# Filler matmuls on the tensor engine in attention-loop slots 24 to 31 and 41 to 50 of every batch but the last

A Trainium2 kernel in raw Bass, reviewed for correctness before it was run.

## The reference

~~~python
import numpy as np
import jax
import jax.numpy as jnp
def _softmax(x, axis=-1):
    return jax.nn.softmax(x, axis=axis)
def _gelu(x):
    return jax.nn.gelu(x, approximate=True)
def _silu(x):
    return jax.nn.silu(x)
def _sigmoid(x):
    return jax.nn.sigmoid(x)
def _layernorm(x, axis=-1, eps=1e-05):
    m = jnp.mean(x, axis=axis, keepdims=True)
    v = jnp.var(x, axis=axis, keepdims=True)
    return (x - m) / jnp.sqrt(v + eps)
def _scatter_add(tgt, idx, src, axis=0):
    return tgt.at[idx].add(src)
def _segment_sum(src, seg, n):
    return jax.ops.segment_sum(src, seg, n)
kernel_name = 'mk_audio_tower_d1_tok_audfeat1024_r4_675259'
def setup_inputs(seed: int=0):
    np.random.seed(seed)
    _w = jnp.asarray
    def _rec_inputs():
        import jax
        import jax.numpy as jnp
        _rk = jax.random.key(seed)
        x = -0.000124254 + 0.999853 * jax.random.normal(jax.random.fold_in(_rk, 1), (8, 750, 256), jnp.float32)
        return x
    x = _rec_inputs()
    def _L0_tok_setup():
        import jax, jax.numpy as jnp
        import numpy as np
        CONTEXT = (-3, 0, 3)
        SUBSAMPLING = 1
        FEAT_DIM = 256
        OUT_DIM = 256
        key = jax.random.key(seed)
        k1, k2, k3 = jax.random.split(key, 3)
        mb, t = (32, 250)
        x = jax.random.normal(k1, (mb, t, FEAT_DIM), dtype=jnp.float32)
        in_dim = FEAT_DIM * len(CONTEXT)
        scale = 1.0 / np.sqrt(in_dim)
        W = jax.random.uniform(k2, (OUT_DIM, in_dim), dtype=jnp.float32, minval=-scale, maxval=scale)
        b = jax.random.uniform(k3, (OUT_DIM,), dtype=jnp.float32, minval=-scale, maxval=scale)
        return {'input': x, 'W': W, 'b': b}
    _L0_tok_all = _L0_tok_setup()
    _L0_tok_in = {k: v for k, v in _L0_tok_all.items() if k in ('W', 'b')}
    del _L0_tok_all
    def _L0_attn_setup():
        import math
        import jax, jax.numpy as jnp
        import numpy as np
        N_EMBD = 256
        N_HEAD = 16
        key = jax.random.key(seed)
        ks = jax.random.split(key, 6)
        C = N_EMBD
        scale = 1.0 / math.sqrt(C)
        x = jax.random.normal(ks[0], (2, 512, C), dtype=jnp.float32)
        Wk = jax.random.normal(ks[1], (C, C), dtype=jnp.float32) * scale
        Wq = jax.random.normal(ks[2], (C, C), dtype=jnp.float32) * scale
        Wv = jax.random.normal(ks[3], (C, C), dtype=jnp.float32) * scale
        Wp = jax.random.normal(ks[4], (C, C), dtype=jnp.float32) * scale
        bp = jax.random.normal(ks[5], (C,), dtype=jnp.float32) * scale
        return {'x': x, 'Wk': Wk, 'Wq': Wq, 'Wv': Wv, 'Wp': Wp, 'bp': bp}
    _L0_attn_all = _L0_attn_setup()
    _L0_attn_in = {k: v for k, v in _L0_attn_all.items() if k in ('Wk', 'Wq', 'Wv', 'Wp', 'bp')}
    del _L0_attn_all
    def _L0_ffn_setup():
        import jax, jax.numpy as jnp
        import numpy as np
        B, S, D, H, E, K = (4, 512, 256, 1024, 4, 2)
        key = jax.random.key(seed)
        ks = jax.random.split(key, 7)
        s1 = 1.0 / np.sqrt(D)
        s2 = 1.0 / np.sqrt(H)
        return {'x': jax.random.normal(ks[0], (B, S, D), jnp.float32), 'w1': jax.random.uniform(ks[1], (E, D, H), jnp.float32, -s1, s1), 'b1': jax.random.uniform(ks[2], (E, H), jnp.float32, -s1, s1), 'w2': jax.random.uniform(ks[3], (E, H, D), jnp.float32, -s2, s2), 'b2': jax.random.uniform(ks[4], (E, D), jnp.float32, -s2, s2), 'wr': jax.random.uniform(ks[5], (D, E), jnp.float32, -s1, s1), 'br': jax.random.uniform(ks[6], (E,), jnp.float32, -s1, s1)}
    _L0_ffn_all = _L0_ffn_setup()
    _L0_ffn_in = {k: v for k, v in _L0_ffn_all.items() if k in ('w1', 'b1', 'w2', 'b2', 'wr', 'br')}
    del _L0_ffn_all
    return {'x': x, 'L0_tok_W': _L0_tok_in['W'], 'L0_tok_b': _L0_tok_in['b'], 'L0_attn_Wk': _L0_attn_in['Wk'], 'L0_attn_Wq': _L0_attn_in['Wq'], 'L0_attn_Wv': _L0_attn_in['Wv'], 'L0_attn_Wp': _L0_attn_in['Wp'], 'L0_attn_bp': _L0_attn_in['bp'], 'L0_ffn_w1': _L0_ffn_in['w1'], 'L0_ffn_b1': _L0_ffn_in['b1'], 'L0_ffn_w2': _L0_ffn_in['w2'], 'L0_ffn_b2': _L0_ffn_in['b2'], 'L0_ffn_wr': _L0_ffn_in['wr'], 'L0_ffn_br': _L0_ffn_in['br']}
def reference(x, L0_tok_W, L0_tok_b, L0_attn_Wk, L0_attn_Wq, L0_attn_Wv, L0_attn_Wp, L0_attn_bp, L0_ffn_w1, L0_ffn_b1, L0_ffn_w2, L0_ffn_b2, L0_ffn_wr, L0_ffn_br):
    import jax
    import jax.numpy as jnp
    def _L0_tok_ref(input, W, b):
        import jax, jax.numpy as jnp
        import numpy as np
        CONTEXT = (-3, 0, 3)
        SUBSAMPLING = 1
        FEAT_DIM = 256
        OUT_DIM = 256
        mb, t, d = input.shape
        offsets = [c - CONTEXT[0] for c in CONTEXT]
        width = CONTEXT[-1] - CONTEXT[0]
        t_out = (t - width - 1) // SUBSAMPLING + 1
        x = jnp.concatenate([input[:, o:o + (t_out - 1) * SUBSAMPLING + 1:SUBSAMPLING, :] for o in offsets], axis=-1)
        return jnp.einsum('btd,od->bto', x, W) + b
    def _L0_attn_ref(x, Wk, Wq, Wv, Wp, bp):
        import math
        import jax, jax.numpy as jnp
        import numpy as np
        N_EMBD = 256
        N_HEAD = 16
        B, T, C = x.shape
        H = N_HEAD
        D = C // H
        def heads(W):
            return (x @ W.T).reshape(B, T, H, D).transpose(0, 2, 1, 3)
        k = heads(Wk)
        q = heads(Wq)
        v = heads(Wv)
        att = jnp.einsum('bhqd,bhkd->bhqk', q, k) / math.sqrt(D)
        causal = jnp.tril(jnp.ones((T, T), dtype=bool))
        att = jnp.where(causal, att, -jnp.inf)
        att = jax.nn.softmax(att, axis=-1)
        y = jnp.einsum('bhqk,bhkd->bhqd', att, v)
        y = y.transpose(0, 2, 1, 3).reshape(B, T, C)
        return y @ Wp.T + bp
    def _L0_ffn_ref(x, w1, b1, w2, b2, wr, br):
        import jax, jax.numpy as jnp
        import numpy as np
        B, S, D, H, E, K = (4, 512, 256, 1024, 4, 2)
        Bx, Sx, Dx = x.shape
        xf = x.reshape(-1, Dx)
        logits = xf @ wr + br
        topk_vals, topk_idx = jax.lax.top_k(logits, K)
        gates = jax.nn.softmax(topk_vals, axis=-1)
        h = jax.nn.gelu(jnp.einsum('nd,edh->enh', xf, w1) + b1[:, None, :], approximate=False)
        y = jnp.einsum('enh,ehd->end', h, w2) + b2[:, None, :]
        c = jnp.einsum('eh,ehd->ed', jax.nn.gelu(b1, approximate=False), w2) + b2
        c_sum = c.sum(axis=0)
        yt = jnp.transpose(y, (1, 0, 2))
        y_sel = jnp.take_along_axis(yt, topk_idx[:, :, None], axis=1)
        c_sel = c[topk_idx]
        out = jnp.einsum('nk,nkd->nd', gates, y_sel - c_sel + c_sum[None, None, :])
        return out.reshape(Bx, Sx, Dx)
    h = _L0_tok_ref(x, L0_tok_W, L0_tok_b)
    h = h + _L0_attn_ref(_layernorm(h, axis=-1), L0_attn_Wk, L0_attn_Wq, L0_attn_Wv, L0_attn_Wp, L0_attn_bp)
    h = h + _L0_ffn_ref(_layernorm(h, axis=-1), L0_ffn_w1, L0_ffn_b1, L0_ffn_w2, L0_ffn_b2, L0_ffn_wr, L0_ffn_br)
    return h
_drawn_inputs = setup_inputs
def setup_inputs(seed=0):
    import zlib
    import numpy as np
    out = dict(_drawn_inputs(seed))
    spreads = {}
    factors = {}
    for name, (base, spread) in spreads.items():
        noise = np.random.default_rng([zlib.crc32(name.encode()), seed]).standard_normal(out[name].shape)
        drawn = base * np.exp(spread * noise) if base else spread * noise
        out[name] = jnp.asarray(drawn.astype(out[name].dtype))
    for name, factor in factors.items():
        out[name] = (out[name] * factor).astype(out[name].dtype)
    return out
~~~

## The kernel before

This version passed the check below.

Parts that the change does not touch are left out, as marked.

~~~python
import numpy as np
import concourse.bass as bass
import concourse.mybir as mybir
from contextlib import ExitStack
fp32, fp32r, bf16 = mybir.dt.float32, mybir.dt.float32r, mybir.dt.bfloat16
i32, u32 = mybir.dt.int32, mybir.dt.uint32
ALU = mybir.AluOpType
ACT = mybir.ActivationFunctionType
AX = mybir.AxisListType
NB, T_IN, D = 8, 750, 256
SHIFTS = (0, 3, 6)
T = T_IN - SHIFTS[-1]
NT = 6
TT = T // NT
HALF = T // 2
NH, DH = 16, 16
NG, HG = 4, 4
KC = D // 128
EPS = 1e-5
NEG = -1.0e30
NE, TOP, H = 4, 2, 1024
NM = H // 128
DA = D + NE
XW = D + 8
CAP = NB * T + 384
BIG = 1 << 20
GATE_STEPS, PLACE_STEPS = 15, 11
assert TT * NT == T and TT <= 128 and HALF <= 512
NPART = 3
K_PARTS = (0, 1, 2, 0, 1, 0)
Q_PARTS = (2, 1, 0, 1, 0, 0)
assert sorted(zip(K_PARTS, Q_PARTS)) == [(k, q) for k in range(NPART) for q in range(NPART) if k + q < NPART]
ROWS = DH * len(K_PARTS)
HM = 128 // DH
MX = ([(5, h, 1, s * HALF, HALF) for h in range(HG) for s in range(2)]
      + [(4, h, 1, s * 310, 310) for h in range(HG) for s in range(2)]
      + [(i, h, 1, 0, (i + 1) * TT) for i in (3, 2) for h in range(HG)]
      + [(1, h, 2, 0, 2 * TT) for h in (0, 2)]
      + [(0, 0, 4, 0, TT)])
ST = ([[(0, h, s * HALF, HALF)] for h in range(HG) for s in range(2)]
      + [[(1, h, TT + s * 310, 310)] for h in range(HG) for s in range(2)]
      + [[(2, h, 2 * TT, 4 * TT)] for h in range(HG)]
      + [[(3, h, 3 * TT, 3 * TT), (5, h, 5 * TT, TT)] for h in range(HG)]
      + [[(4, h, 4 * TT, 2 * TT), (4, h + 1, 4 * TT, 2 * TT)] for h in (0, 2)])
NMX, NST = len(MX), len(ST)
MXB, STB, PAB = 2, 2, 2
assert (NG * NMX) % MXB == 0 and (NG * NST) % STB == 0
PV_ORDER = (0, 1, 2, 3, 5, 4)
PV_AFTER = (8, 16, 20, 24, 24, 26)
LEAD = 12
PV_LAG = 4
PB = 3
def part_at(n, t):
    return t if n // 2 % 2 == 0 else NPART - 1 - t
def later(value):
    return not isinstance(value, int) or value > 0
def mx_events(first, last):
    for u in range(first, last):
        yield "mx", u
        g, k = divmod(u, NMX)
        if g and k in (1, 3, 4):
            yield {1: "mx_row", 3: "mx_turn", 4: "mx_neg"}[k], g - 1
def front_events():
    for i in range(NT):
        yield "tok", i
    yield "x_load", 1
    yield "norm", 0
    for i in range(NT):
        yield "xn", i
    for n in range(4):
        yield "turn", n
    for p in range(3):
        yield "bias", p
    yield "h1_store", 0
    for n in range(8):
        yield "qk", n
        if n in (5, 7):
            yield "load_stack", n - 5
            yield "load_stack", n - 4
    yield from mx_events(0, NMX + LEAD)
def pv_events(g):
    for o in range(NT):
        yield NST * g + PV_AFTER[o] + PV_LAG, ("pv", (g, o))
    yield NST * (g + 1) + PV_LAG + 1, ("pv_copy", g)
def body_events(first, last):
    beside = {}
    def put(s, *event):
        beside.setdefault(s, []).append(event)
    for g in range(-1 if not first else 0, NG):
        for s, event in pv_events(g):
            if 0 <= s < NG * NST:
                put(s, *event)
    for i in range(NT):
        put(5 + i, "v", i)
        if not last:
            put(11 + 2 * i, "tok", i)
        if not first:
            put(23 + 2 * i, "proj", i)
    if not first:
        put(6, "fold", -1)
        put(10, "recip", -1)
        put(11, "spread_out", -1)
        put(14, "spread_in", -1)
        put(1, "scale", -2)
        put(20, "scale", -1)
        put(4, "late_stack", 2)
        put(19, "late_stack", NG - 1)
        put(36, "norm2", 0)
        for i, s in enumerate((39, 40, 42, 43, 45, 46)):
            put(s, "scale2", i)
        put(42, "h2_store", 0)
        for p, s in enumerate((48, 49, 51, 52)):
            put(s, "gate", p)
        put(54, "count", 0)
        put(55, "place", 0)
        put(56, "place", 1)
        for i, s in enumerate((58, 61, 64, 67, 71, 74, 78, 81, 84, 88, 91, 95)):
            put(57 + 2 * i if last else s, "scatter", i)
    for g, s in ((0, 45), (1, 60), (2, 86)):
        put(s, "fold", g)
    put(73, "recip", 0)
    put(75, "spread_out", 0)
    put(79, "spread_in", 0)
    for n, (load, split, store) in enumerate(((2, 10, 13), (19, 26, 29), (47, 57, 62), (67, 76, 98))):
        if last:
            load, split, store = ((2, 8, 11), (14, 19, 21), (24, 29, 31), (34, 39, 41))[n]
        put(load, "wload", n)
        put(split, "wsplit", n)
        put(store, "wstore", n)
    if not first:
        put(7, "res_load", -1)
    if last:
        put(64, "res_load", 0)
    if not last:
        for p in range(2 * KC):
            put(2 + 2 * p, "x", p)
        put(22, "norm", 0)
        for i in range(NT):
            put(24 + 2 * i, "xn", i)
        for n, s in enumerate((30, 32, 35, 36)):
            put(s, "turn", n)
        for p, s in enumerate((35, 36, 37)):
            put(s, "bias", p)
        put(53, "h1_store", 0)
        for n in range(4):
            put(38 + 3 * n, "qk", n)
            put(59 + 3 * n, "qk", n + 4)
        put(51, "load_stack", 0)
        put(72, "load_stack", 1)
        put(35, "x_load", 1)
    else:
        for s, kind in ((68, "mx_row"), (70, "mx_turn"), (72, "mx_neg")):
            put(s, kind, NG - 1)
        for m, s in enumerate(W2_SLOT):
            put(s, "w2_load", m)
        put(30, "early_consts", 0)
        put(58, "early_table", 0)
        put(50, "small_load", 0)
        put(74, "early_load", 0)
        put(86, "early_load", 1)
    mx_at = NMX + LEAD
    mx_end = NG * NMX if last else NG * NMX + NMX + LEAD
    for s in range(NG * NST):
        want = min(NMX + LEAD + (s + 1) * NMX // NST, mx_end)
        g, k = divmod(s, NST)
        yield "st", s
        yield from mx_events(mx_at, want)
        mx_at = max(mx_at, want)
        for o in range(NT):
            if PV_AFTER[o] == k + 1:
                yield "mask", (g, o)
        yield from beside.get(s, ())
def bank_in_turn(events):
    held, turning = [], False
    for e in events:
        if turning and e[0] in ("v", "proj", "tok", "turn", "qk", "h1_store", "load_stack", "h2_store",
                                  "norm2", "scale2", "gate", "count", "place", "scatter"):
            held.append(e)
            continue
        yield e
        if e[0] == "mx_turn":
            turning = True
        if e[0] == "mx_neg":
            turning = False
            yield from held
            held = []
HOLDERS = ("tok", "turn", "qk", "v", "proj", "count", "mx_turn")
def bank_table():
    table, used = {}, [0]
    def emit(events, b, a):
        for kind, n in events:
            if kind in HOLDERS:
                table[kind, b, a, n] = used[0] % PAB
                used[0] += 1
    over_batches(None, emit)
    for side, kind, n in ending():
        if side == "tail":
            emit([(kind, n)], NB, NB + 1)
    table["count", NB, NB + 1, 0] = PAB - 1
    return table
def over_batches(eng, emit):
    emit(front_events(), 0, 0)
    for b in range(NB):
        emit(bank_in_turn(body_events(b == 0, b == NB - 1)), b, b + 1)
TILE, TB = 384, 3
NTL = (TOP * NB * T + NE * (TILE - 1)) // TILE
NCH = NE * NM
BEHIND = 2
W1RUN = 2048
L1B, HFB, HPB, XGB = 3, 4, 4, 4
KMAX = -(-NB * T // TILE)
W2_SLOT = (20, 25, 30, 35, 46, 51, 56, 61)
FIRST = 4
assert FIRST <= -(-(TOP * (NB - 1) * T - NE * (TILE - 1)) // TILE) and FIRST <= XGB
def ending():
    for s, (kind, n) in sorted(pv_events(-1)):
        if s >= 0:
            yield "tail", kind, n
    for kind, n in (("fold", -1), ("scale", -2), ("gelu", 0), ("recip", -1), ("spread_out", -1), ("prelude", 0)):
        yield "tail", kind, n
    yield "expert", "const", 0
    yield "expert", "const", 1
    for kind in ("spread_in", "scale"):
        yield "tail", kind, -1
    yield "expert", "feed", 1
    yield "expert", "flip", (0, 0)
    yield "expert", "flip", (0, 1)
    for t in range(NTL):
        for s in range(NM):
            at = t * NM + s
            yield "expert", "l1", at
            for kind, n in BESIDE.get(at, ()):
                yield "tail", kind, n
            if at == 3:
                yield "expert", "sum", 0
            if t and s < BEHIND:
                yield "expert", "l2", at - BEHIND
                if s == BEHIND - 1:
                    yield "expert", "y", t - 1
            if s >= BEHIND:
                yield "expert", "l2", at - BEHIND
            if s == 0:
                yield "expert", "offset", t
                if t:
                    yield "expert", "offs", t - 1
# ... lines 246 to 260 left out
BESIDE = {1: [("proj", i) for i in range(NT)], 2: [("h2_store", 0), ("norm2", 0)],
# ... lines 262 to 266 left out
ACC_AT = (14, 15)
def layer(nc, xT, tokWT, tokW, tokb, wkT, wqT, wvT, wpT, wp, bp, bcols, wr, br, wall, h1_s, qk_s, r_s, out, ws, xs, b1T, b2, base):
    with ExitStack() as es:
        memory = ExitStack()
        def sb(name, shape, dt=fp32):
            return memory.enter_context(nc.sbuf_tensor(name, shape, dt))
        def ps(name, shape):
            return memory.enter_context(nc.psum_tensor(name, shape, fp32))
        def keep(name, shape, dt=fp32):
            return es.enter_context(nc.sbuf_tensor(name, shape, dt))
        def keep_bank(name, shape):
            return es.enter_context(nc.psum_tensor(name, shape, fp32))
# ... lines 279 to 323 left out
        br_row = sb("br_row", [TT, NE])
        earlier = sb("earlier", [TT, TT], bf16)
        every = sb("every", [TT, TT], bf16)
        ones = sb("ones", [128, TT])
        before = sb("before", [TT, NE, NE])
# ... lines 329 to 350 left out
        pvb = ps("pvb", [128, 2, 512])
        pabs = [ps(f"pab{i}", [128, 512]) for i in range(PAB)]
        pab = pabs[0]
        bank_at = bank_table()
        memory.close()
# ... lines 356 to 395 left out
        def sem(name):
            return es.enter_context(nc.semaphore(name))
# ... lines 398 to 438 left out
        TABLE_STEPS, EARLY_STEPS = 17, 16
# ... lines 440 to 565 left out
        def _(pool):
            pool.memset(ones[:, :], 1.0).then_inc(ones_ready, 1)
            pool.wait_ge(ones_ready, 1)
            def emit(events, b, a):
                for kind, n in events:
# ... lines 571 to 629 left out
                    if kind == "early_consts":
# ... lines 631 to 636 left out
                        pool.iota(ecap[:, :], pattern=[[CAP, NE]], base=0, channel_multiplier=0,
                                  allow_small_or_imprecise_dtypes=True).then_inc(consts2, 1)
                        pool.iota(eidx[:, :], pattern=[[1, NE]], base=0, channel_multiplier=0,
                                  allow_small_or_imprecise_dtypes=True).then_inc(consts2, 1)
                        pool.iota(steps[:, :], pattern=[[TILE, KMAX]], base=0, channel_multiplier=0,
                                  allow_small_or_imprecise_dtypes=True).then_inc(consts2, 1)
                        pool.iota(tidx[:, :], pattern=[[1, NTL]], base=0, channel_multiplier=0,
                                  allow_small_or_imprecise_dtypes=True).then_inc(consts2, 1)
                        pool.wait_ge(consts2, 6)
                        pool.affine_select(out=ident2[:, :], in_=ident2[:, :], compare_op=ALU.not_equal, fill=1.0, base=0,
# ... lines 647 to 687 left out
            pool.wait_ge(consts, 5)
            for m, v in ((earlier[:, :], 1.0), (every[:, :], 1.0), (before[:, :, :], 1.0),
                         (restart[:, :, :], 1.0), (xrow[:, :, :], 0.0)):
                pool.memset(m, v).then_inc(route_consts, 1)
            for e in range(NE):
                pool.memset(base[:, e:e + 1], float(e * CAP)).then_inc(route_consts, 1)
            pool.wait_ge(route_consts, 9)
            pool.affine_select(out=earlier[:, :], in_=earlier[:, :], compare_op=ALU.is_gt, fill=0.0, base=0,
                               pattern=[[1, TT]], channel_multiplier=-1).then_inc(route_consts, 1)
            pool.affine_select(out=before[:, :, :], in_=before[:, :, :], compare_op=ALU.is_gt, fill=0.0, base=0,
# ... lines 698 to 714 left out
        def _(act):
# ... lines 716 to 724 left out
            def emit(events, b, a):
                for kind, n in events:
                    held, at = {"place": ("count", 0), "mx_neg": ("mx_turn", n)}.get(kind, (kind, n))
                    if held in HOLDERS:
                        pab = pabs[bank_at[held, b, a, at]]
                    if kind == "st":
                        g, k = divmod(n, NST)
# ... lines 732 to 844 left out
        def _(dve):
# ... lines 846 to 854 left out
            dve.wait_ge(rows_loaded, 16 * 3)
            dve.tensor_copy(projw[:, :, D:DA], pabs[1][:, 24:32].rearrange("p (c e) -> p c e", e=NE)).then_inc(extra_evac, 1)
            dve.tensor_copy(tokb_row[:, D:DA], pabs[1][0:TT, 40:44]).then_inc(extra_evac, 1)
            dve.tensor_copy(bp_row[:, D:DA], pabs[1][0:TT, 44:48]).then_inc(extra_evac, 1)
            dve.tensor_copy(wr_sum[:, :], pabs[1][0:TT, 48:52]).then_inc(extra_evac, 1)
            dve.wait_ge(extra_evac, 5)
            dve.wait_ge(w_top, 3)
# ... lines 862 to 865 left out
            def emit(events, b, a):
                for kind, n in events:
                    held, at = {"place": ("count", 0), "mx_neg": ("mx_turn", n)}.get(kind, (kind, n))
                    if held in HOLDERS:
                        pab = pabs[bank_at[held, b, a, at]]
                    if kind == "tok":
                        dve.wait_ge(tok_full, a * NT + n + 1)
# ... lines 873 to 1097 left out
                        dve.wait_ge(table_step, 10)
                        dve.scalar_tensor_tensor(rows[:, 0:rest_of, :], rows[:, 0:rest_of, :], float(TILE),
                                                 cnt[:, :].unsqueeze(1).broadcast_to(both), ALU.mult, ALU.min).then_inc(table_step, 1)
                        dve.tensor_tensor(mine[:, 0:rest_of, :], owner[:, 0:rest_of].unsqueeze(2).broadcast_to(both),
                                          eidx[:, :].unsqueeze(1).broadcast_to(both), ALU.is_equal).then_inc(table_step, 1)
                        dve.wait_ge(table_step, 12)
                        dve.tensor_tensor(rows[:, 0:rest_of, :], rows[:, 0:rest_of, :], ecap[:, :].unsqueeze(1).broadcast_to(both),
                                          ALU.add).then_inc(table_step, 1)
                        dve.wait_ge(table_step, 13)
                        dve.tensor_tensor(rows[:, 0:rest_of, :], rows[:, 0:rest_of, :], mine[:, 0:rest_of, :], ALU.mult).then_inc(table_step, 1)
                        dve.wait_ge(table_step, 14)
                        with nc.allow_low_precision(reason="whole numbers below 2**24"):
                            dve.tensor_reduce(table[:, FIRST:NTL], rows[:, 0:rest_of, :], AX.X, ALU.add).then_inc(table_step, 1)
                        dve.tensor_copy(table[:, NTL + FIRST:2 * NTL], owner[:, 0:rest_of]).then_inc(table_step, 1)
                        dve.tensor_copy(table[:, 2 * NTL:2 * NTL + NE], base[0:1, :]).then_inc(table_step, 1)
            def expert(kind, n):
                if kind == "flip":
                    t, c = n
                    dve.wait_ge(turn2_top, t * KC + c + 1)
                    dve.tensor_tensor(x2T[1][:, t % 2, c, :], rb[:, 0:TILE], x2T[0][:, t % 2, c, :].bitcast(fp32),
                                      ALU.subtract).then_inc(turn2_evac, 1)
                if kind == "offset":
                    dve.wait_ge(early_step, EARLY_STEPS)
                    if n >= FIRST:
                        dve.wait_ge(table_step, TABLE_STEPS)
                    e = owner_of(dve, n)
                    dve.wait_ge(xg_loaded[n % XGB], 16 * (n // XGB + 1))
                    dve.tensor_copy(gcol[:, n % 2, :], xg[:, n % XGB, :, bass.ds(e + (D + 1), 1)].rearrange("p i o -> p (i o)")
                                    ).then_inc(gcol_ready, 1)
                if kind == "const":
                    dve.wait_ge(small_loaded, 32)
                    dve.wait_ge(c_full, n + 1)
                    for k in range(2):
                        e = 2 * n + k
                        dve.tensor_tensor(crow[:, e, :], rb[:, D * k:D * k + D], b2row[:, e, :], ALU.add).then_inc(c_step, 1)
                if kind == "sum":
                    if n == 0:
                        dve.wait_ge(c_step, NE)
                        dve.tensor_tensor(csum[:, :], crow[:, 0, :], crow[:, 1, :], ALU.add).then_inc(c_step, 1)
                        for e in range(2, NE):
                            dve.wait_ge(c_step, NE + e - 1)
                            dve.tensor_tensor(csum[:, :], csum[:, :], crow[:, e, :], ALU.add).then_inc(c_step, 1)
                        dve.tensor_tensor(dall[:, :, :], b2row[:, :, :], crow[:, :, :], ALU.subtract).then_inc(c_step, 1)
                        dve.wait_ge(c_step, 2 * NE)
                        for e in range(NE):
                            dve.tensor_tensor(dall[:, e, :], dall[:, e, :], csum[:, :], ALU.add).then_inc(c_step, 2)
                if kind == "l1":
                    if n >= HPB:
                        dve.wait_ge(l2_full, n + 1 - HPB)
                    dve.wait_ge(gelu_done, n + 1)
                    dve.tensor_copy(hp[0][:, n % HPB, :], hf[:, n % HFB, :]).then_inc(h_top, 1)
                    dve.wait_ge(h_top, n + 1)
                    dve.tensor_tensor(hp[1][:, n % HPB, :], hf[:, n % HFB, :], hp[0][:, n % HPB, :].bitcast(fp32),
                                      ALU.subtract).then_inc(h_split, 1)
                if kind == "y":
                    dve.wait_ge(offs_ready, (n + 1) * TB)
                    if n >= 2:
                        dve.wait_ge(acc_added, (n - 1) * TB)
                    for i in range(TB):
                        if i < TB - 1:
                            dve.wait_ge(y_full, n * (TB - 1) + i + 1)
                        else:
                            dve.wait_ge(l2_full, (n + 1) * NM)
                        dve.scalar_tensor_tensor(yo[:, n % 2, i, :], yb[i][:, 0:D], gcol[:, n % 2, i:i + 1], offs[:, n % 2, i, :],
                                                 ALU.mult, ALU.add).then_inc(y_evac, 1)
            over_batches(dve, emit)
            for side, kind, n in ending():
                if side == "tail":
                    emit([(kind, n)], NB, NB + 1)
                else:
                    expert(kind, n)
        @block.tensor
        def _(pe):
            pe.wait_ge(raw_loaded, 32)
            for c in range(3 * KC):
                for k in range(KC):
                    done = nc.tensor.matmul(pab[:, NE * c:NE * c + NE], tok_raw[:, k, 128 * c:128 * c + 128], wr_sb[:, k, :],
                                            start=(k == 0), stop=(k == KC - 1))
            done.then_inc(extra_full, 1)
            pe.wait_ge(extra_loaded, 16 * 3)
            pe.wait_ge(ones_ready, 1)
            for c in range(KC):
                for k in range(KC):
                    nc.tensor.matmul(pabs[1][:, 24 + NE * c:24 + NE * c + NE], wp_rows[:, k, 128 * c:128 * c + 128], wr_sb[:, k, :],
                                     start=(k == 0), stop=(k == KC - 1))
            for n in range(3):
                for k in range(KC):
                    side = ones[:, :] if n == 2 else bcol[:, k, n:n + 1].broadcast_to([128, TT])
                    done = nc.tensor.matmul(pabs[1][0:TT, 40 + NE * n:40 + NE * n + NE], side, wr_sb[:, k, :],
                                            start=(k == 0), stop=(k == KC - 1))
            done.then_inc(extra_full, 1)
            pe.wait_ge(w_split, 2)
            bank_by = [(extra_evac, 1), (extra_evac, 5)]
            def take_bank(pab, by, value):
                k = pabs.index(pab)
                if bank_by[k] is not None:
                    pe.wait_ge(*bank_by[k])
                bank_by[k] = (by, value)
            def split_product(out, lhs, rhs):
                steps = [(c, x, w) for c in range(len(lhs[0])) for x, w in ((0, 0), (0, 1), (1, 0))]
                for n, (c, x, w) in enumerate(steps):
                    done = nc.tensor.matmul(out, lhs[x][c], rhs[w][c], start=(n == 0), stop=(n == len(steps) - 1))
                return done
            def emit(events, b, a):
                for kind, n in events:
                    held, at = {"place": ("count", 0), "mx_neg": ("mx_turn", n)}.get(kind, (kind, n))
                    if held in HOLDERS:
                        pab = pabs[bank_at[held, b, a, at]]
                    if kind == "tok":
                        if n == 0:
                            pe.wait_ge(x_split, a * KC + KC)
                        take_bank(pab, tok_evac, a * NT + n + 1)
                        split_product(pab[0:TT, 0:DA],
                                      [[xp[p][:, c, TT * n + o:TT * n + o + TT] for o in SHIFTS for c in range(KC)] for p in range(2)],
                                      [[tokw[p][:, c, :] for c in range(3 * KC)] for p in range(2)]).then_inc(tok_full, 1)
                    if kind == "turn":
                        c, half = n % 2, n // 2
                        if a == 0 and n == 0:
                            pe.wait_ge(consts, 5)
                        pe.wait_ge(xn_ready, a * NT + 3 * half + 3)
                        take_bank(pab, turn_evac, a * 4 + n + 1)
                        for i in range(3):
                            done = nc.tensor.transpose(pab[:, TT * i:TT * i + TT], xn[:, 3 * half + i, 128 * c:128 * c + 128],
                                                       ident[0:TT, 0:TT])
                        done.then_inc(turn_full, 1)
                    if kind == "qk":
                        m, which, half = n // 4, n // 2 % 2, n % 2
                        if a == 0 and n == 0:
                            pe.wait_ge(w_split, 3)
                        pe.wait_ge(turn_evac, a * 4 + 2 * half + 2)
                        take_bank(pab, qk_evac, a * 8 + n + 1)
                        split_product(pab[:, 0:HALF],
                                      [[qkvw[p][:, KC * which + c, 128 * m:128 * m + 128] for c in range(KC)] for p in range(2)],
                                      [[xnT[p][:, c, half * HALF:(half + 1) * HALF] for c in range(KC)] for p in range(2)]
                                      ).then_inc(qk_full, 1)
                    if kind == "v":
                        if b == 0 and n == 0:
                            pe.wait_ge(zeroed, 1)
                        pe.wait_ge(turn_evac, b * 4 + 4)
                        take_bank(pab, v_evac, b * NT + n + 1)
                        split_product(pab[0:TT, 0:D],
                                      [[xnT[p][:, c, TT * n:TT * n + TT] for c in range(KC)] for p in range(2)],
                                      [[qkvw[p][:, 2 * KC + c, :] for c in range(KC)] for p in range(2)]).then_inc(v_full, 1)
                    if kind == "proj":
                        if n == 0:
                            pe.wait_ge(scaled, 2 * b)
                        take_bank(pab, proj_evac, b * NT + (n + 1 - NT))
                        for c in range(KC):
                            done = nc.tensor.matmul(pab[0:TT, 0:DA], yT[:, c, TT * n:TT * n + TT], projw[:, c, :],
                                                    start=(c == 0), stop=(c == KC - 1))
                        done.then_inc(proj_full, 1)
                    if kind == "count":
                        if b == 1:
                            pe.wait_ge(route_consts, 13)
                        pe.wait_ge(gate_step, (b - 1) * GATE_STEPS + 14)
                        take_bank(pab, place_step, (b - 1) * PLACE_STEPS + 2)
                        nc.tensor.matmul(pab[0:TT, 0:NE], earlier[:, :], rowsum[:, :], start=True, stop=True)
                        nc.tensor.matmul(pab[0:TT, NE:2 * NE], every[:, :], rowsum[:, :], start=True, stop=True).then_inc(count_full, 1)
                    if kind == "mx":
                        g, k = divmod(n, NMX)
                        i, h, heads, k0, w = MX[k]
                        if k == 0:
                            pe.wait_ge(stack_loaded[g % NG], b * (16 * 6) + 16 * 6 * (g // NG + 1))
                        if later(b * (NG * NMX) + n + 1 - MXB):
                            pe.wait_ge(mx_red, b * (NG * NMX) + n + 1 - MXB)
                        for e in range(heads):
                            out = mxb[n % MXB][0:TT, e * w:(e + 1) * w]
                            done = nc.tensor.matmul(out, qst[g % NG][0:ROWS, h + e, TT * i:TT * i + TT],
                                                    kst[g % NG][0:ROWS, h + e, k0:k0 + w], start=True, stop=True)
                        done.then_inc(mx_full, 1)
                    if kind == "mx_turn":
                        pe.wait_ge(row_max, b * NG + n + 1)
                        take_bank(pab, neg_split, b * (4 * NG) + 4 * n + 2)
                        nc.tensor.transpose(pab[0:HG * NT, 0:TT], mxg[:, :], ident[0:TT, 0:TT]).then_inc(max_full, 1)
                    if kind == "st":
                        g, k = divmod(n, NST)
                        if k == 0:
                            pe.wait_ge(negm_loaded, b * (48 * NG) + 48 * (g + 1))
                            if b == 0:
                                pe.wait_ge(kst_ones, g + 1)
                        if later(b * (NG * NST) + n + 1 - STB):
                            pe.wait_ge(exp_done, b * (NG * NST) + n + 1 - STB)
                        at = 0
                        for j, h, q0, w in ST[k]:
                            out = stb[n % STB][0:TT, at:at + w]
                            done = nc.tensor.matmul(out, kst[g][:, h, TT * j:TT * j + TT], qst[g][:, h, q0:q0 + w],
                                                    start=True, stop=True)
                            at += w
                        done.then_inc(st_full, 1)
                    if kind == "pv":
                        g, o = n
                        j = PV_ORDER[o]
                        pe.wait_ge(mask_done, b * (NG * NT) + g * NT + o + 1)
                        if o == 0:
                            if b == 0 and g == 0:
                                pe.wait_ge(pvb_clear, 1)
                            if g == 0:
                                pe.wait_ge(v_evac, b * NT + NT)
                            if later(b * NG + g):
                                pe.wait_ge(pv_copied, b * NG + g)
                        for s in range(2):
                            q0, q1 = max(TT * j, s * HALF), (s + 1) * HALF
                            if q0 >= q1:
                                continue
                            for h in range(HG):
                                if j in prob:
                                    p = prob[j][0:TT, h, q0 - TT * j:q1 - TT * j]
                                else:
                                    p = prob35[:, h, 0:3 * TT] if j == 3 else prob35[:, h, 3 * TT:4 * TT]
                                done = nc.tensor.matmul(pvb[2 * DH * h:2 * DH * h + DH + 1, s, q0 - s * HALF:q1 - s * HALF],
                                                        vaug[:, j, HG * (g % NG) + h, :], p, start=(j == 0),
                                                        stop=(j == (2 if s == 0 else 4)))
                        done.then_inc(pv_full, 1)
            owners = {}
            def expert(kind, n):
                if kind == "flip":
                    t, c = n
                    if n == (0, 0):
                        pe.wait_ge(c_step, NE)
                        pe.wait_ge(consts2, 7)
                    pe.wait_ge(xg_loaded[t % XGB], 16 * (t // XGB + 1))
                    if t * KC + c:
                        pe.wait_ge(turn2_evac, t * KC + c)
                    for i in range(TB):
                        done = nc.tensor.transpose(rb[:, 128 * i:128 * i + 128], xg[:, t % XGB, i, 128 * c:128 * c + 128],
                                                   ident2[:, :])
                    done.then_inc(turn2_full, 1)
                if kind == "const":
                    if n == 0:
                        pe.wait_ge(mx_red, NB * (NG * NMX))
                        pe.wait_ge(gb_split, 1)
                    else:
                        pe.wait_ge(c_step, 2)
                    for k in range(2):
                        e = 2 * n + k
                        for m in range(NM):
# ... lines 1334 to 1336 left out
                            for x, w in ((0, 0), (0, 1), (1, 0)):
                                done = nc.tensor.matmul(rb[:, D * k:D * k + D], gb1p[x][:, col].broadcast_to([128, 128]),
                                                        w2p[w][:, e, m, :], start=(m == 0 and (x, w) == (0, 0)),
                                                        stop=(m == NM - 1 and x == 1))
                    done.then_inc(c_full, 1)
                if kind == "l1":
# ... lines 1343 to 1355 left out
                    for k, (c, x, w) in enumerate(passes):
                        done = nc.tensor.matmul(l1b[n % L1B][:, 0:TILE], w1s[t % 2][:, w, c, 128 * m:128 * m + 128],
                                                x2T[x][:, t % 2, c, :], start=(k == 0), stop=(k == len(passes) - 1))
                    done.then_inc(l1_full, 1)
                if kind == "l2":
# ... lines 1361 to 1367 left out
                    for i in range(TB):
                        if m == 0 and t:
                            pe.wait_ge(y_evac, (t - 1) * TB + i + 1)
                        for x, w in ((0, 0), (0, 1), (1, 0)):
                            done = nc.tensor.matmul(yb[i][:, 0:D], hp[x][:, n % HPB, 128 * i:128 * i + 128],
                                                    w2p[w][:, bass.ds(owners[t], 1), m, :], start=(m == 0 and (x, w) == (0, 0)),
                                                    stop=(m == NM - 1 and x == 1))
# ... lines 1375 to 1383 left out
def program(nc, x, tok_WT, tok_W, tok_b, WkT, WqT, WvT, WpT, Wp, bp, bcols, wr, br, wall, b1T, b2, out):
    h1_s = nc.dram_tensor("h1_s", [NB, T, DA], fp32, kind="Internal").ap()
    r_s = nc.dram_tensor("r_s", [2 * HG * NT, TT], fp32, kind="Internal").ap()
    qk_s = nc.dram_tensor("qk_s", [NB, 2, KC, NPART, DH, HM, T], bf16, kind="Internal").ap()
    ws = nc.dram_tensor("ws", [2 * NE, 128, 2, KC * H], fp32, kind="Internal").ap()
    xs = nc.dram_tensor("xs", [NE * CAP, XW], fp32, kind="Internal").ap()
    with ExitStack() as es:
        base = es.enter_context(nc.sbuf_tensor("base", [TT, NE], fp32))
        layer(nc, x, tok_WT, tok_W, tok_b, WkT, WqT, WvT, WpT, Wp, bp, bcols, wr, br, wall,
              h1_s, qk_s, r_s, out, ws, xs, b1T, b2, base)
def kernel(x, L0_tok_W, L0_tok_b, L0_attn_Wk, L0_attn_Wq, L0_attn_Wv, L0_attn_Wp, L0_attn_bp,
# ... lines 1395 to 1410 left out
    args = [nc.dram_tensor(name, a.shape, mybir.dt.from_np(a.dtype), kind="ExternalInput").ap()
            for name, a in arrays.items()]
    out = nc.dram_tensor("out", (NB, T, D), fp32, kind="ExternalOutput").ap()
# ... lines 1414 to 1416 left out
~~~

## The change

The tensor engine has thin stretches in the per-batch schedule, and its clock drops when it sits idle. The change adds a `keep_busy` event in chosen slots that issues four small bf16 matmuls on the resident constants `every` and `earlier`. Their product goes to columns 384 to 507 of the first shared PSUM bank, which no other step uses, and nobody reads it. Results should stay the same while the real matmuls around these slots run at the faster clock.

~~~diff
--- before.py
+++ after.py
@@ -49,8 +49,9 @@
 PV_AFTER = (8, 16, 20, 24, 24, 26)
 LEAD = 12
 PV_LAG = 4
 PB = 3
+KEPT_BUSY = tuple(range(24, 32)) + tuple(range(41, 51))
 def part_at(n, t):
     return t if n // 2 % 2 == 0 else NPART - 1 - t
 def later(value):
     return not isinstance(value, int) or value > 0
@@ -126,8 +127,11 @@
             load, split, store = ((2, 8, 11), (14, 19, 21), (24, 29, 31), (34, 39, 41))[n]
         put(load, "wload", n)
         put(split, "wsplit", n)
         put(store, "wstore", n)
+    if not last:
+        for s in KEPT_BUSY:
+            put(s, "keep_busy", 0)
     if not first:
         put(7, "res_load", -1)
     if last:
         put(64, "res_load", 0)
@@ -1209,8 +1213,11 @@
                         take_bank(pab, tok_evac, a * NT + n + 1)
                         split_product(pab[0:TT, 0:DA],
                                       [[xp[p][:, c, TT * n + o:TT * n + o + TT] for o in SHIFTS for c in range(KC)] for p in range(2)],
                                       [[tokw[p][:, c, :] for c in range(3 * KC)] for p in range(2)]).then_inc(tok_full, 1)
+                    if kind == "keep_busy":
+                        for k in range(4):
+                            nc.tensor.matmul(pabs[0][0:TT, 384:384 + TT], every[:, :], earlier[:, :], start=True, stop=True)
                     if kind == "turn":
                         c, half = n % 2, n // 2
                         if a == 0 and n == 0:
                             pe.wait_ge(consts, 5)
~~~

## The check

The check is the build for the chip, then a run in the instruction-level simulator with its race detector on. The run must end, and the outputs must be finite and agree with the reference within bounds. The ways it can end:

A. it passes
B. a data race: two accesses to the same memory (SBUF, PSUM or DRAM) that nothing orders, a PSUM bank conflict among them
C. a semaphore race: a wait that different increments can meet, or an increment or clear that is not ordered with a wait and can change what the wait sees
D. deadlock or hang: instructions wait on each other for ever, whether the build finds the cycle, the simulator stops, or the run times out
E. NaN or inf turns up in an output or on the way
F. wrong values: finite, but they differ from the reference by more than the check allows
G. a read of memory that was never written or still holds another tile's data, or an access out of bounds
H. the build refuses the kernel: no space, an operand or instruction that the hardware rules do not allow, or a check of the builder such as low-precision accumulation
I. the chip stops the program with an error

## The review, before the run

**Shape and build.** `TT` is 744 / 6 = 124, so `pabs[0][0:TT, 384:384 + TT]` ends at column 508 of 512. Both operands are bf16 [124, 124]. The event is not in `HOLDERS`, so `bank_table` is unchanged. The visible `emit` bodies select with `if kind ==`, so other engines should ignore it. Safe.

**Values.** The users of a shared bank need at most 372 columns (`turn` 3·124, `qk` 372, `tok` and `proj` 260), so no bytes overlap. `start=True` clears the bank's written-bits. However, each accumulation group in `pabs` is issued in one piece by `split_product` or a local loop, so no open group is cut. `count` already puts two `start=True` products side by side in one bank. Safe.

**Operands.** Pool writes `every` and `earlier`, and the only visible tensor wait, `pe.wait_ge(route_consts, 13)`, comes with `count` at b = 1. The filler already reads them at b = 0, slot 24. The first `pv` is at slot 12 and waits on `mask_done`. If Pool does the masks, which is likely but not shown, that increment follows the constants in Pool's order. The reuse of this memory after `memory.close()` is not a concern: the last batch has no filler, and a later `count` still needs both tensors.

**Semaphores.** The filler neither waits nor increments, so no count shifts and no new cycle can form.

**The PSUM bank.** This deserves the least trust. Every other steady-state user of `pabs` goes through `take_bank`, which waits until the previous occupant is evacuated. The filler skips it. The Trainium skill's PSUM page says two engines may not access the same bank and 32-partition quadrant at once, even at disjoint columns. Partitions 0 to 123 touch all four quadrants, so free columns give no protection.

Bank assignment, by counting holders:
- The front uses 0 to 18: six `tok`, four `turn`, eight `qk`, one `mx_turn`.
- In batch 0, `v` takes 19 to 24.
- `tok` and `mx_turn` 1 take 25 to 31.
- `turn` 0 at slot 30 is number 32, so it uses `pabs[0]`.
- `turn` 1 to 3 take 33 to 35, `qk` 0 takes 36, and `qk` 1 takes 37.
- `mx_turn` 2 is number 38, so it uses `pabs[0]`. It belongs to `mx` 84, at slot 44.
- `qk` 2 is held until after `mx_neg` and takes 39. `qk` 3 at slot 47 takes 40, so it uses `pabs[0]`.

At slot 30 the filler precedes `turn` 0. At slot 31 the tensor engine runs `st` 31, `mx` 71 and then the filler:
- `st` 31 waits `exp_done` ≥ 30, which covers exponentials through slot 29.
- `mx` 71 waits `mx_red` ≥ 70, which covers reductions through `mx` 69, also slot 29.
- The evacuation of `turn` 0 comes after the slot-30 work on whichever engine does it, so neither wait covers it.
- `pv_copy` at slot 31 adds no tensor wait.

The four filler matmuls therefore write `pabs[0]` while a vector or scalar instruction may still be reading columns 0 to 371 of it.

The case at slot 44 is plainer. `mx_turn` 2 transposes into `pabs[0]`, and the filler follows in the tensor stream with no wait between them. The reader for `mx_neg` starts on `max_full`. `bank_in_turn` does not hold `keep_busy` back. Slot 48, after `qk` 3, is the same pattern.

Evacuations three or more slots old are covered by the `exp_done` and `mx_red` lags. That is why slot 24 is clean after `tok` 4, and slot 41 after `qk` 0. The newer ones are not covered.

The startup code points the same way: it puts its second group in `pabs[1]`, away from the bank the first group leaves for evacuation.

The remaining doubt is whether the detector judges PSUM by bank or only by bytes. By bytes there is no overlap and the run would pass.

A 0.13, B 0.80, C 0.01, D 0.01, E 0.01, F 0.01, G 0.01, H 0.01, I 0.01

Forecast: B

## The result

The version failed with a data race.

~~~text
PsumBankConflict: PSUM bank conflict (core 0): Activation READ(pab0) and the earlier PE WRITE(pab0) both use PSUM bank 6, partitions 0-31, and nothing orders them: the earlier instruction is PE instruction #527 and engine Activation is only synchronized with PE instructions through #521. Two engines may not access one 2048-byte PSUM bank within the same 32-partition quadrant at the same time, reads included and whether or not their bytes overlap (here partitions 0-123 on PE and 0-127 on Activation): the bank is one single-ported RAM per partition and the hardware does not arbitrate. On trn2 the NEFF runs to completion and NRT reports TRAINIUM_NC_ERROR_TYPE_PSUM_COLLISION (NRT_EXEC_COMPLETED_WITH_ERR, code 1004), a colliding read can return corrupted data and a colliding Activation or DVE write is mostly dropped; measured for every pairing of a PE write, an Activation read or write and a DVE read or write in one block, clean across quadrants and across banks. Order the two with a semaphore wait, or put them on different banks. (neuron-cc's scheduler fences such pairs, in a pass concourse does not run; Tile serializes the accesses to each PSUM bank.)
Prior Instruction I-18727 :  PE Matmult out=[dt.float32@pab0_set+384:[[512, 124], [1, 124]]] in=[dt.bfloat16@earlier_set:[[124, 124], [1, 124]], dt.bfloat16@every_set:[[124, 124], [1, 124]]] start_tensor_calc=True stop_tensor_calc=True tile_size=(128, 128) tile_position=(0, 0) 
Current Instruction I-4643 : ACT Activation wait:S[turn_full]>=5 out=[dt.float32r@xnT0_set:[[1488, 128], [1, 372]]] in=[dt.float32@pab0_set:[[512, 128], [1, 372]], 0, 1, 0] func=ActivationFunctionType.Copy  update:S[turn_top]++1
~~~

## The repair

A later version passed the same check. Against the failing version:

~~~diff
--- before.py
+++ after.py
@@ -44,19 +44,19 @@
       + [[(4, h, 4 * TT, 2 * TT), (4, h + 1, 4 * TT, 2 * TT)] for h in (0, 2)])
 NMX, NST = len(MX), len(ST)
 MXB, STB, PAB = 2, 2, 2
 assert (NG * NMX) % MXB == 0 and (NG * NST) % STB == 0
 PV_ORDER = (0, 1, 2, 3, 5, 4)
 PV_AFTER = (8, 16, 20, 24, 24, 26)
 LEAD = 12
 PV_LAG = 4
 PB = 3
-KEPT_BUSY = tuple(range(24, 32)) + tuple(range(41, 51))
+KEPT_BUSY = tuple(range(24, 28)) + tuple(range(41, 51))
 def part_at(n, t):
     return t if n // 2 % 2 == 0 else NPART - 1 - t
 def later(value):
     return not isinstance(value, int) or value > 0
 def mx_events(first, last):
     for u in range(first, last):
         yield "mx", u
         g, k = divmod(u, NMX)
         if g and k in (1, 3, 4):
@@ -1210,19 +1210,20 @@
                     if kind == "tok":
                         if n == 0:
                             pe.wait_ge(x_split, a * KC + KC)
                         take_bank(pab, tok_evac, a * NT + n + 1)
                         split_product(pab[0:TT, 0:DA],
                                       [[xp[p][:, c, TT * n + o:TT * n + o + TT] for o in SHIFTS for c in range(KC)] for p in range(2)],
                                       [[tokw[p][:, c, :] for c in range(3 * KC)] for p in range(2)]).then_inc(tok_full, 1)
                     if kind == "keep_busy":
                         for k in range(4):
-                            nc.tensor.matmul(pabs[0][0:TT, 384:384 + TT], every[:, :], earlier[:, :], start=True, stop=True)
+                            nc.tensor.matmul(pvb[0:DH + 1, 1, 0:TT], earlier[:, 0:1].broadcast_to([TT, DH + 1]), every[:, :],
+                                             start=False, stop=False)
                     if kind == "turn":
                         c, half = n % 2, n // 2
                         if a == 0 and n == 0:
                             pe.wait_ge(consts, 5)
                         pe.wait_ge(xn_ready, a * NT + 3 * half + 3)
                         take_bank(pab, turn_evac, a * 4 + n + 1)
                         for i in range(3):
                             done = nc.tensor.transpose(pab[:, TT * i:TT * i + TT], xn[:, 3 * half + i, 128 * c:128 * c + 128],
                                                        ident[0:TT, 0:TT])
~~~

## Which parts matter

Each of these was run through the same check:

- only the part of the repair at lines 53 to 53 (from `KEPT_BUSY = tuple(range(24, 32)) + tuple(range(41, 51))`) of the failing version: failed with a data race ("PsumBankConflict: PSUM bank conflict (core 0): DVE READ(pab0) and the earlier PE WRITE(pab0) both use PSUM bank 6, partitions 0-31, and nothing orders them: the earlier instruction is PE instruction #600 and engine DVE is only synchronized with PE instructions through #590. Two engines may not access one 2048-byte PSUM bank within the same 32-partition quadrant at the same time, reads included and whether or not their bytes overlap (here partitions 0-123 on PE and 0-23 on DVE): the bank is one single-ported RAM per partition and the hardware does not arb")

## Why

**The fault.** The added lines write a shared PSUM bank without claiming it:

`nc.tensor.matmul(pabs[0][0:TT, 384:384 + TT], every[:, :], earlier[:, :], start=True, stop=True)`

The other events of the loop that write `pabs` call `take_bank`. It waits on the semaphore of the previous occupant's evacuation. The filler waits on nothing, and its free columns do not help, because the rule covers a whole bank in each 32-partition quadrant.

**First message.**
- The reading Activation has `wait:S[turn_full]>=5`. Since `turn` counts `a * 4 + n + 1`, this is `turn` 0 with a = 1, placed at slot 30 of batch 0.
- Activation is synchronized through #521, which is the last transpose of that `turn`.
- At slot 31, `st` 31 has one piece (#522) and `mx` 71 has one head (#523). The four fillers are #524 to #527, and #527 is the write named.
- The only tensor waits between are `exp_done` ≥ 30 and `mx_red` ≥ 70, which reach back to slot 29. Nothing makes the tensor engine wait for the copy of `turn` 0.
- The slot-30 filler is harmless to this reader. It is issued before `turn` 0, so `turn_full` covers it.

**The run of the slot list alone.** Removing slots 28 to 31 clears this pair, and the next one appears.
- With 12 fillers fewer before it, `turn` 0 now ends at #509.
- Slots 31 to 45 then issue, up to `mx` 85: 15 `st`, 20 `mx`, 9 `turn`, 8 `pv`, 12 `qk`, one `mx_turn` and 16 fillers. That is 81 instructions, so `mx` 85 is #590.
- `mx_neg` follows `mx` 85, so the DVE is synchronized exactly to #590.
- The held `qk` 2 takes #591 to #596 and the slot-45 fillers take #597 to #600.
- The DVE read of partitions 0-23 matches `pab[0:HG * NT, 0:TT]`, written by `mx_turn`. The conflict is with #600.

Dropping these four slots alone therefore moved the symptom and did not cure it.

**What the repair does.** Since the slot list alone fails, the other part is needed: the new destination, `pvb[0:DH + 1, 1, 0:TT]`, with `start=False`.
- In slots 24 to 27 and 41 to 50 the second half of `pvb` is inside an open accumulation. `pv` of group 0 runs at slots 12 to 30 and `pv` of group 1 at slots 38 to 56.
- `pv` 0 of a group waits for `pv_copied` (the very first one for `pvb_clear`) before it writes. The copy's code is not printed; by its slot and the semaphore's name it reads after `pv_full` of the group's last `pv`. Tensor-engine order puts every filler between those two points.
- The stationary operand is column 0 of `earlier`. `affine_select` with `is_gt`, pattern step 1 and multiplier -1 leaves that column all zero.
- `pv` with j = 0 has written columns 0 to 371 of that half. The filler therefore adds zero to elements already written, and with `start=False` it clears no written-bits.

This is a cure: a real ordering now exists.

**The slot list.** With the new destination the shorter list still has a use. At slot 30 `keep_busy` comes after the last `pv` of group 0, and slot 31 holds `pv_copy`. Fillers there would write `pvb` beside its reader. The destination change alone was not run, so this is reasoning from the code. Slots 28 and 29 look removable only for margin (not run).

**Not settled.** Whether other fillers of the failing version, such as those at slots 46 to 50, also conflict is not shown, because each message printed names one pair. Whether the filler gains any speed is not shown either.

## On a chip

Yes, wherever the two accesses overlap in time. The Trainium skill's PSUM page says the hardware does not arbitrate a bank and quadrant, the run ends with status 1004, and colliding reads mostly return wrong data, so `xnT0` could be corrupted. The tool message gives the same status and says that a colliding read can return corrupted data.

## The review in hindsight

The forecast was right, and so was the place. The deciding step was to ask what the tensor engine had waited for at slot 31. The review worked out that `exp_done` ≥ 30 and `mx_red` ≥ 70 reach only slot 29, so the evacuation of `turn` 0 was uncovered. That is the pair reported first.

One supporting claim was wrong: "The case at slot 44 is plainer." It rested on "The reader for `mx_neg` starts on `max_full`." In `mx_events`, `mx_turn` comes at k = 3 and `mx_neg` at k = 4, after one more `mx`. The second run's message has the DVE synchronized through #590, which by count is `mx` 85, and the slot-44 fillers (#585 to #588) precede it. The unordered filler is the one at slot 45, after the held `qk` 2. Reading where `mx_neg` sits among the events would have suggested this.

The remark that `bank_in_turn` does not hold `keep_busy` back is true but decides nothing, since the slot-45 filler comes after `mx_neg` anyway. The review also left open whether the detector judges by bytes; the message says it judges by bank and quadrant.

## What to carry to other kernels

When an instruction is added that writes PSUM, treat the whole bank in each quadrant it touches as its operand; unused columns are not free space. If a bank is handed over through a helper such as `take_bank`, a writer that skips the helper needs its own proof against every access by another engine to that bank and quadrant. Dropping some of its slots is not that proof: here it exposed the next reader. For a filler put in a bank that its own engine holds open, check that it is issued after the group's first write and before the signal to the reader, that it lands on elements already written, that it adds exactly zero, and that it clears no written-bits.
